# A change to a kernel

A Trainium2 kernel in raw Bass. Each change is traced through the code before it is run; then its result is given, and at the end why.

## The inputs

From the reference program:

~~~python
kernel_name = 'mk_conv_seq_d1_conv_nchw512_be1c3b'
_drawn_inputs = setup_inputs
def setup_inputs(seed: int = 0):
    np.random.seed(seed)
    _w = jnp.asarray
    def _rec_inputs():
        import jax
        import jax.numpy as jnp
        _gk = jax.random.key(seed)
        x = 7.22e-05 + 1 * jax.random.normal(jax.random.fold_in(_gk, 1), (16, 512, 32, 32), jnp.float32)
        return x
    x = _rec_inputs()
    def _L0_conv_setup():
        import jax, jax.numpy as jnp
        import numpy as np
        EPS_W = 0.0001
        EPS_PIX = 1e-08
        B_CONTRIB = 0.3
        def normalize_weight(w, eps=EPS_W):
            O = w.shape[0]
            fan_in = w.size // O
            wf = w.reshape(O, fan_in)
            n = jnp.linalg.norm(wf, axis=1, keepdims=True)
            alpha = np.float32(np.sqrt(1.0 / fan_in, dtype=np.float32))
            return (wf / (eps + alpha * n)).reshape(w.shape)
        def pixnorm(x, eps=EPS_PIX):
            return x / jnp.sqrt(jnp.mean(x * x, axis=-1, keepdims=True) + eps)
        key = jax.random.key(seed)
        k1, k2, k3 = jax.random.split(key, 3)
        B, C, H, W = (16, 512, 32, 32)
        x = jax.random.normal(k1, (B, C, H, W), dtype=jnp.float32)
        w_proj = jax.random.normal(k2, (3 * C, C, 1, 1), dtype=jnp.float32)
        w_out = jax.random.normal(k3, (C, C, 1, 1), dtype=jnp.float32)
        return {'x': x, 'w_proj': w_proj, 'w_out': w_out}
    _L0_conv_all = _L0_conv_setup()
    _L0_conv_in = {k: v for k, v in _L0_conv_all.items() if k in ('w_proj', 'w_out', )}
    del _L0_conv_all
    return {
        "x": x,
        "L0_conv_w_proj": _L0_conv_in["w_proj"],
        "L0_conv_w_out": _L0_conv_in["w_out"],
    }
def setup_inputs(seed=0):
    import zlib
    import numpy as np
    out = dict(_drawn_inputs(seed))
    spreads = {}
    factors = {}
    for name, (base, spread) in spreads.items():
        noise = np.random.default_rng([zlib.crc32(name.encode()), seed]).standard_normal(out[name].shape)
        drawn = base * np.exp(spread * noise) if base else spread * noise
        out[name] = jnp.asarray(drawn.astype(out[name].dtype))
    for name, factor in factors.items():
        out[name] = (out[name] * factor).astype(out[name].dtype)
    return out
~~~

## The kernel

This version passes the check below. Lines that stand in the diff are not repeated here, as marked.

~~~python
from contextlib import ExitStack
from math import sqrt
import numpy as np
import concourse.bass as bass
from concourse import mybir
F32 = mybir.dt.float32
F32R = mybir.dt.float32r
F16 = mybir.dt.float16
I32 = mybir.dt.int32
ACT = mybir.ActivationFunctionType
ALU = mybir.AluOpType
AX = mybir.AxisListType
P = 128
B, C, H, W = 16, 512, 32, 32
N = H * W
D = 64
HEADS = C // D
PAIRS = HEADS // 2
O3 = 3 * C
CT = C // P
NT = N // P
NH = 512
PAIR_O = 6 * D
EPS_W = 1e-4
EPS_PIX = 1e-8
B_CONTRIB = 0.3
A_C, B_C = np.float32(1.0 - B_CONTRIB), np.float32(B_CONTRIB)
DIV = float(np.sqrt(A_C * A_C + B_C * B_C, dtype=np.float32))
FAN_IN = float(np.sqrt(C, dtype=np.float32))
ALPHA = float(np.sqrt(1.0 / C, dtype=np.float32))
QK_SCALE = 1.0 / sqrt(sqrt(D))
QK_UP = 2.0 ** 10
V_UP = 2.0 ** 12
WO_UP = 2.0 ** 14
# ... lines 35 to 56 stand in the diff
    wp_in = w_proj.rearrange("(m p) c a b -> p m (c a b)", p=P)
    wo_in = w_out.rearrange("(m p) c a b -> p m (c a b)", p=P)
    WP_TILES, WO_TILES = O3 // P, C // P
    W_TILES = WP_TILES + WO_TILES
    W_GROUPS = W_TILES // 4
    with ExitStack() as ctx:
        def sb(name, shape, dt):
            return ctx.enter_context(nc.sbuf_tensor(name, shape, dt))
        def pb(name, shape, dt):
            return ctx.enter_context(nc.psum_tensor(name, shape, dt))
        def sem(name):
            return ctx.enter_context(nc.semaphore(name))
        wpT_hi = sb("wpT_hi", [P, CT, O3], F32R)
# ... lines 70 to 82 stand in the diff
        rs_unit = sb("rs_unit", [P, NT, 6], F32)
        qk_pair = sb("qk_pair", [P, NT, 2, 5 * D], F16)
        qkT = sb("qkT", [P, 2, 3, N], F16)
        VCOLS = 2 * D + 1
        v_pair = sb("v_pair", [P, 4, NT, VCOLS + 1], F16)
        e_tile = sb("e_tile", [P, 2, 2, NH], F32)
        probs = sb("probs", [P, 2, 2, NT, NH], F16)
# ... lines 90 to 102 stand in the diff
        ps_score = pb("ps_score", [P, 2, 2, NH], F32)
        ps_pv = pb("ps_pv", [P, 2, NH], F32)
        ps_proj = pb("ps_proj", [P, NH], F32)
        ps_aux = pb("ps_aux", [P, NH], F32)
        ps_aux16 = ps_aux[:, :].bitcast(F16)
        w_loaded = [sem(f"w_loaded{g}") for g in range(W_GROUPS)]
        ident_made = sem("ident_made")
        consts_set = sem("consts_set")
        w_squared = sem("w_squared")
        w_step = sem("w_step")
        w_scaled = sem("w_scaled")
        w_turned = sem("w_turned")
        w_high = sem("w_high")
        w_low = sem("w_low")
        x_loaded = [sem(f"x_loaded{i}") for i in range(2)]
        x_high = sem("x_high")
        x_split = sem("x_split")
        proj_done = sem("proj_done")
        squared = sem("squared")
        proj_copied = sem("proj_copied")
        reduced = sem("reduced")
        norm_step = sem("norm_step")
        scaled = sem("scaled")
        qk_high = sem("qk_high")
        v_high = sem("v_high")
        qk_low = sem("qk_low")
        v_low = sem("v_low")
        qk_turned = sem("qk_turned")
        qkT_copied = sem("qkT_copied")
# ... lines 132 to 137 stand in the diff
        pv_inverted = sem("pv_inverted")
        pv_added = sem("pv_added")
        res_scaled = sem("res_scaled")
        res_high = sem("res_high")
        res_low = sem("res_low")
        res_turned = sem("res_turned")
        resT_copied = sem("resT_copied")
        out_done = sem("out_done")
        x_res_loaded = [sem(f"x_res_loaded{i}") for i in range(2)]
        out_added = sem("out_added")
        out_scaled = sem("out_scaled")
        out_stored = [sem(f"out_stored{i}") for i in range(2)]
        def after(eng, semaphore, count):
            if isinstance(count, int) and count <= 0:
# ... lines 152 to 165 stand in the diff
                body(b)
            body(B - 1, nxt=False)
            body(B, cur=False, nxt=False)
# ... lines 169 to 179 stand in the diff
            def load_x(b, piece):
                n = 8 * b + piece
                after(sp, x_split, n - 1)
                sp.dma_start(x_raw[:, piece % 2, :],
                             x_in[bass.ds(b, 1), piece // 2, :, (piece % 2) * NH:(piece % 2 + 1) * NH]
                             .rearrange("a p n -> p (a n)")).then_inc(x_loaded[piece % 2], 16)
            def load_residual(b, k):
                after(sp, out_stored[k % 2], 16 * (4 * b + k // 2))
                sp.dma_start(x_res[:, k % 2, :],
                             x_in[bass.ds(b, 1), k // 2, :, (k % 2) * NH:(k % 2 + 1) * NH]
                             .rearrange("a p n -> p (a n)")).then_inc(x_res_loaded[k % 2], 16)
            def store(b, k):
                sp.wait_ge(out_scaled, 8 * b + k + 1)
                sp.dma_start(out_v[bass.ds(b, 1), k // 2, :, (k % 2) * NH:(k % 2 + 1) * NH]
                             .rearrange("a p n -> p (a n)"),
# ... lines 195 to 209 stand in the diff
                sp.dma_start(w_raw[:, 4 * g:4 * g + 4, :], src).then_inc(w_loaded[g], 16)
            timeline(sp, task)
            for i in range(2):
                sp.wait_ge(out_stored[i], 16 * 4 * B)
        @block.scalar
        def _(act):
            def square(b, n):
                act.wait_ge(proj_done, 32 * b + n + 1)
# ... lines 218 to 238 stand in the diff
                after(act, scores_done, 8 * (8 * b + h - 1))
                act.activation(qkT[:, h % 2, a, :], ps_aux16, ACT.Copy).then_inc(qkT_copied, 1)
            def exp(b, t):
                act.wait_ge(scores_done, SLOTS * b + t + 1)
# ... lines 243 to 248 stand in the diff
                act.activation(pv_low[:, t % 2, :], ps_pv[:, t % 2, D + 1:VCOLS], ACT.Copy) \
                    .then_inc(pv_low_copied, 1)
            def finish(b, k):
                act.wait_ge(out_added, 8 * b + k + 1)
# ... lines 253 to 275 stand in the diff
                    act.wait_ge(w_squared, m)
                act.activation(w_scratch, w_raw[:, m, :], ACT.Square,
                               accum_out=w_sumsq[:, m:m + 1]).then_inc(w_squared, 1)
            for m in range(W_TILES):
                act.wait_ge(w_turned, m + 1)
                turned = ps_score[:, m % 2, 0, :].rearrange("p (t o) -> p t o", o=P)
                if m < WP_TILES:
                    act.activation(wpT_hi[:, :, m * P:(m + 1) * P], turned, ACT.Copy).then_inc(w_high, 1)
                else:
                    o = (m - WP_TILES) * P
                    act.activation(woT_hi[:, :, o:o + P], turned, ACT.Copy, scale=WO_UP).then_inc(w_high, 1)
            act.wait_ge(consts_set, 4)
# ... lines 288 to 313 stand in the diff
            def reduce(b, n):
                dve.wait_ge(squared, 32 * b + n + 1)
                if n % NT == 0:
                    after(dve, norm_step, (RSQRT_STEPS + 2) * (4 * b + n // NT))
# ... lines 318 to 359 stand in the diff
            def add_low(b, t):
                it = t % 4
                if it == 0:
                    after(dve, res_low, 16 * b + t // 4)
                dve.wait_ge(pv_low_copied, SLOTS * b + t + 1)
                dve.reciprocal(inv_sum[:, it:it + 1], ps_pv[:, t % 2, D:D + 1]).then_inc(pv_inverted, 1)
                dve.tensor_tensor(pv_sum[:, it, :], ps_pv[:, t % 2, 0:D], pv_low[:, t % 2, :],
                                  ALU.add).then_inc(pv_added, 1)
            def split_res(b, u):
                h, half = u // 2, u % 2
                cols = slice((h % 2) * D, (h % 2 + 1) * D)
# ... lines 371 to 391 stand in the diff
                dve.scalar_tensor_tensor(out=x_res[:, k % 2, :], in0=ps_aux[:, :],
                                         scalar=float(B_C) / float(A_C) / (V_UP * WO_UP),
# ... lines 394 to 428 stand in the diff
            dve.memset(unit[:, :, 0:2], sqrt(D) * QK_SCALE * QK_UP).then_inc(consts_set, 1)
            dve.memset(unit[:, :, 2:3], sqrt(D) * V_UP).then_inc(consts_set, 1)
            dve.wait_ge(consts_set, 4)
# ... lines 432 to 439 stand in the diff
            dve.wait_ge(w_step, n + 2)
            dve.tensor_scalar(w_rs[:, :], w_rs[:, :], FAN_IN, None, ALU.mult).then_inc(w_step, 1)
            dve.wait_ge(w_step, n + 3)
            dve.reciprocal(w_rs[:, :], w_rs[:, :]).then_inc(w_step, 1)
            dve.wait_ge(w_step, n + 4)
            for m in range(W_TILES):
                dve.tensor_scalar(w_raw[:, m, :], w_raw[:, m, :], w_rs[:, m:m + 1], None,
                                  ALU.mult).then_inc(w_scaled, 1)
            for m in range(W_TILES):
                dve.wait_ge(w_high, m + 1)
                turned = ps_score[:, m % 2, 0, :].rearrange("p (t o) -> p t o", o=P)
                if m < WP_TILES:
                    cols = slice(m * P, (m + 1) * P)
                    dve.tensor_tensor(wpT_lo[:, :, cols], turned, wpT_hi[:, :, cols].bitcast(F32),
                                      ALU.subtract).then_inc(w_low, 1)
                else:
                    cols = slice((m - WP_TILES) * P, (m - WP_TILES + 1) * P)
                    dve.scalar_tensor_tensor(out=woT_lo[:, :, cols], in0=turned, scalar=WO_UP,
                                             in1=woT_hi[:, :, cols], op0=ALU.mult,
                                             op1=ALU.subtract).then_inc(w_low, 1)
            dve.wait_ge(w_turned, W_TILES)
# ... lines 461 to 486 stand in the diff
                    pe.wait_ge(copied, per * (b + e) + count)
            def turn_qk(b, m, s):
# ... lines 489 to 496 stand in the diff
                                      qk_pair[:, nt, h % 2, first:first + 2 * D], ident16[:, :])
                mm.then_inc(qk_turned, 1)
            def score(b, t):
                h, half, k = t // HEAD_SLOTS, t // UNIT_SLOTS % 2, t % UNIT_SLOTS
                if t % HEAD_SLOTS == 0:
                    pe.wait_ge(qkT_copied, 3 * (8 * b + h + 1))
                after(pe, exp_done, SLOTS * b + t - 1)
                q = qkT[:, h % 2, 0, half * NH:(half + 1) * NH]
                for jj in range(2):
                    keys = slice((2 * k + jj) * P, (2 * k + jj + 1) * P)
                    pe.matmul(ps_score[:, t % 2, jj, :], qkT[:, h % 2, 1, keys], q, start=True, stop=False)
                    mm = pe.matmul(ps_score[:, t % 2, jj, :], qkT[:, h % 2, 2, keys], q,
                                   start=False, stop=True)
                mm.then_inc(scores_done, 1)
            def attend(b, t):
                u, it = t // 4, t % 4
# ... lines 513 to 520 stand in the diff
                    parts = [(0, VCOLS), (1, D + 1)]
                    if jt == NT - 1:
                        parts.reverse()
                    for part, cols in parts:
                        mm = pe.matmul(ps_pv[:, t % 2, 0:cols], probs[:, u % 2, part, jt, queries],
                                       v_pair[:, h % 4, jt, 0:cols], start=(jt == 0 and part == 0),
                                       stop=(jt == NT - 1 and part == 0))
                mm.then_inc(pv_done, 1)
            def turn_res(b, m, s):
                p, part = m // 2, m % 2
# ... lines 531 to 576 stand in the diff
            pe.wait_ge(consts_set, 4)
            timeline(pe, task)
_INS = {"x": "x", "L0_conv_w_proj": "w_proj", "L0_conv_w_out": "w_out"}
def kernel(**inputs):
    import concourse.bacc as _bacc
    from concourse.bass_utils import run_bass_kernel_spmd as _run
    nc = _bacc.Bacc("TRN2", target_bir_lowering=False, num_devices=1)
    arrays, args = {}, []
    for name, short in _INS.items():
        a = np.ascontiguousarray(inputs[name])
        arrays[f"in_{short}"] = a
        args.append(nc.dram_tensor(f"in_{short}", a.shape, mybir.dt.from_np(a.dtype),
                                   kind="ExternalInput").ap())
    args.append(nc.dram_tensor("out_0", (B, C, H, W), F32, kind="ExternalOutput").ap())
    prepare_and_attend(nc, *args)
    r = _run(nc, [arrays], core_ids=[0])
    return r.results[0]["out_0"]
~~~

## The check

Each version is built for the chip and then run in the instruction-level simulator with its race detector on. The run must end, and the outputs must be finite and agree with the reference within bounds. A version can fail by a data race, a semaphore race, a deadlock, NaN or inf, wrong values, a read of memory that it has not written, or a refusal by the build. The simulator fills memory that was never written with NaN and refuses most reads of bytes that still belong to an earlier tile. The race detector takes semaphore waits and drains, with what follows from them, as order. Queue order serves between TensorE's matmuls and transposes, except in the row-tile case below; on another engine it does not order a compute instruction's write after an earlier compute instruction's read, whatever the distance. It also counts as data races, when nothing orders them, two engines on one PSUM bank and 32-partition quadrant, reads included; two matmuls from different row tiles of one tiling mode into one bank and quadrant; and two Pool instructions in which different Q7 cores both read or both write the same 16 partitions, the cores being counted from each operand's start partition. A wait on an engine's compute instruction covers its earlier compute instructions. Most reads of SBUF or PSUM bytes last written under another tensor's name are refused, padding included.

## Change 1, to the kernel above

~~~diff
--- before.py
+++ after.py
@@ -35,22 +35,36 @@
 PROB_SHIFT = 3.0
 RSQRT_SEED = 1597463007.0
 SLOTS = 64
+TICKS = 4
 UNIT_SLOTS = 4
 HEAD_SLOTS = 8
 PAIR_SLOTS = 16
-PROJ_AT = [PAIR_SLOTS * p - 24 + o for p in range(PAIRS) for o in (0, 1, 3, 4, 6, 7, 9, 10)]
-NORM_AT = [PAIR_SLOTS * p - 13 for p in range(PAIRS)]
-SCALE_AT = [PAIR_SLOTS * p - 12 + hh for p in range(PAIRS) for hh in range(2)]
-HIGH_AT = [PAIR_SLOTS * p - 11 + hh for p in range(PAIRS) for hh in range(2)]
-LOW_AT = [PAIR_SLOTS * p - 10 + hh for p in range(PAIRS) for hh in range(2)]
-TURN_QK_AT = [PAIR_SLOTS * p + o for p in range(PAIRS) for o in (-7, -5, -3, 1, 3, 5)]
+def ticks(*offsets):
+    return [round(TICKS * (PAIR_SLOTS * p + o)) for p in range(PAIRS) for o in offsets]
+SCORE, EXP, HIGH_P, LOW_P = 1, 2, 3, 3
 PV_LAG = 5
-RES_AT = [UNIT_SLOTS * u + PV_LAG + 3 for u in range(2 * HEADS)]
-TURN_RES_AT = [PAIR_SLOTS * p + 23 + o for p in range(PAIRS) for o in range(2)]
-OUT_AT = [SLOTS + o for o in (10, 12, 14, 15, 16, 18, 20, 22)]
-SPLIT_AT = [-29, -29, -28, -28, -27, -27, -26, -26]
-FIRST_SLOT = -32
-LAST_SLOT = SLOTS + 26
+ATTEND, COPY_LOW, ADD_LOW = 0, 1, 2
+ACT_HIGH = (3,)
+PROJ_STEP = 0.75
+PROJ_AT = ticks(*[-24 + 0.5 + PROJ_STEP * i for i in range(2 * NT)])
+PROJ_COPY_AT = [at + 2 for at in PROJ_AT[1::2]]
+REDUCE_AT = [at + 5 for at in PROJ_AT[1::2]]
+NORM_AT = ticks(-11.75, -11.25, -10.75)
+SCALE_AT = ticks(-10.25, -9.75, -7.5, -6.75)
+HIGH_AT = ticks(-9.5, -9, -6.25, -5.75)
+LOW_AT = ticks(-8.75, -8.25, -7.75, -5.5, -5, -4.5)
+TURN_QK_AT = ticks(-4, -3, -2, 0.5, 2, 3.5)
+COPY_QKT_AT = [at + 1 for at in TURN_QK_AT]
+SPLIT_RES_AT = [TICKS * (UNIT_SLOTS * u + PV_LAG + 3) + 3 for u in range(2 * HEADS)]
+TURN_RES_AT = [round(TICKS * o) for o in (27.25, 28, 39, 40, 55, 56, 70, 71)]
+COPY_RES_AT = [at + 1 for at in TURN_RES_AT]
+OUT_AT = [round(TICKS * (SLOTS + o)) for k in (8.5, 10.5, 15, 19.5, 21, 22.5, 24, 25.5) for o in (k, k + 0.5)]
+ADD_OUT_AT = [at + 3 for at in OUT_AT[1::2]]
+FINISH_AT = [at + 4 for at in ADD_OUT_AT]
+SPLIT_AT = [round(TICKS * o) for o in (-27, -26.5, -26, -25.5, -25, -24.75, -24.5, -24)]
+X_HIGH_AT = [at - 2 for at in SPLIT_AT]
+FIRST_TICK = -33 * TICKS
+LAST_TICK = (SLOTS + 30) * TICKS
 def prepare_and_attend(nc, x, w_proj, w_out, out):
     x_in = x.rearrange("b (t p) h w -> b t p (h w)", p=P)
     out_v = out.rearrange("b (t p) h w -> b t p (h w)", p=P)
@@ -70,13 +84,13 @@
         wpT_lo = sb("wpT_lo", [P, CT, O3], F32R)
         woT_hi = sb("woT_hi", [P, CT, C], F16)
         woT_lo = sb("woT_lo", [P, CT, C], F16)
-        ident32 = sb("ident32", [P, P], F32)
         ident16 = sb("ident16", [P, P], F16)
         x_raw = sb("x_raw", [P, 2, NH], F32)
         x_hi = sb("x_hi", [P, CT, N], F32R)
         x_lo = sb("x_lo", [P, CT, N], F32R)
         proj = sb("proj", [P, NT, PAIR_O], F32)
         squares = sb("squares", [P, 2, PAIR_O], F32)
+        ident32 = squares[:, 0, 0:P]
         sumsq = sb("sumsq", [P, NT, 6], F32)
         rs = sb("rs", [P, NT, 6], F32)
         rs_t = sb("rs_t", [P, NT, 6], F32)
@@ -90,13 +104,13 @@
         pv_low = sb("pv_low", [P, 2, D], F32)
         pv_sum = sb("pv_sum", [P, 4, D], F32)
         inv_sum = sb("inv_sum", [P, 4], F32)
-        res_pair = sb("res_pair", [P, 2, NT, 2 * D], F16)
+        res_pair = sb("res_pair", [P, 2, 2, NT, 2 * D], F16)
         resT = sb("resT", [P, 2, CT, N], F16)
         x_res = sb("x_res", [P, 2, NH], F32)
         shift = sb("shift", [P, 1], F32)
         w_sumsq = sb("w_sumsq", [P, W_TILES], F32)
         w_rs = sb("w_rs", [P, W_TILES], F32)
-        w_rs_t = sb("w_rs_t", [P, W_TILES], F32)
+        w_rs_t = e_tile[:, 1, 0, 0:W_TILES]
         w_raw = probs[:, :, :, :, :].rearrange("p a b j n -> p (a b j n)").bitcast(F32) \
             .rearrange("p (m c) -> p m c", c=C)
         w_scratch = e_tile[:, 0, 0, :]
@@ -132,6 +146,7 @@
         scores_done = sem("scores_done")
         exp_done = sem("exp_done")
         probs_high = sem("probs_high")
+        probs_high_act = sem("probs_high_act")
         probs_low = sem("probs_low")
         pv_done = sem("pv_done")
         pv_low_copied = sem("pv_low_copied")
@@ -152,14 +167,15 @@
                 return
             eng.wait_ge(semaphore, count)
         def timeline(eng, task):
+            span = SLOTS * TICKS
             def body(b, prev=True, cur=True, nxt=True):
-                for s in range(SLOTS):
-                    if prev and s + SLOTS <= LAST_SLOT:
-                        task(b - 1, s + SLOTS)
+                for s in range(span):
+                    if prev and s + span <= LAST_TICK:
+                        task(b - 1, s + span)
                     if cur:
                         task(b, s)
-                    if nxt and s - SLOTS >= FIRST_SLOT:
-                        task(b + 1, s - SLOTS)
+                    if nxt and s - span >= FIRST_TICK:
+                        task(b + 1, s - span)
             body(-1, prev=False, cur=False)
             body(0, prev=False)
             with eng.Fori(1, B - 1) as b:
@@ -169,11 +185,11 @@
         block = ctx.enter_context(nc.Block())
         @block.gpsimd
         def _(pool):
-            pool.memset(ident32[:, :], 0.0).then_inc(ident_made, 1)
+            pool.memset(ident32, 0.0).then_inc(ident_made, 1)
             pool.memset(ident16[:, :], 0.0).then_inc(ident_made, 1)
             pool.wait_ge(ident_made, 2)
-            for t in (ident32, ident16):
-                pool.affine_select(out=t[:, :], in_=t[:, :], compare_op=ALU.not_equal, fill=1.0, base=0,
+            for t in (ident32, ident16[:, :]):
+                pool.affine_select(out=t, in_=t, compare_op=ALU.not_equal, fill=1.0, base=0,
                                    pattern=[[-1, P]], channel_multiplier=1).then_inc(ident_made, 1)
         @block.sync
         def _(sp):
@@ -195,15 +211,15 @@
                              x_res[:, k % 2, :]).then_inc(out_stored[k % 2], 16)
             def task(b, s):
                 for piece, at in enumerate(SPLIT_AT):
-                    if at - 2 == s:
+                    if at - 2 * TICKS == s:
                         load_x(b, piece)
-                if s == OUT_AT[0] - 2:
+                if s == OUT_AT[0] - 4 * TICKS:
                     load_residual(b, 0)
                     load_residual(b, 1)
-                for k, at in enumerate(OUT_AT):
+                for k, at in enumerate(FINISH_AT):
                     if at + 1 == s:
                         store(b, k)
-                        if k + 2 < len(OUT_AT):
+                        if k + 2 < len(FINISH_AT):
                             load_residual(b, k + 2)
             for g in range(W_GROUPS):
                 src = wp_in[:, 4 * g:4 * g + 4, :] if 4 * g < WP_TILES else wo_in
@@ -218,21 +234,29 @@
                 after(act, reduced, 32 * b + n - 1)
                 act.activation(squares[:, n % 2, :], ps_proj[:, 0:PAIR_O], ACT.Square).then_inc(squared, 1)
             def copy_proj(b, n):
-                if n % NT == 0:
-                    after(act, qk_low, 8 * b + 2 * (n // NT))
-                    after(act, v_low, 8 * b + 2 * (n // NT))
+                if n % (NT // 2) == 0:
+                    done = 8 * b + n // (NT // 2) - 1
+                    after(act, qk_low, 2 * done)
+                    after(act, v_low, done)
                 act.activation(proj[:, n % NT, :], ps_proj[:, 0:PAIR_O], ACT.Copy).then_inc(proj_copied, 1)
-            def high(b, h):
-                hh = h % 2
-                act.wait_ge(scaled, 8 * b + h + 1)
-                after(act, qk_turned, 3 * (8 * b + h - 1))
-                src = proj[:, :, hh * 3 * D:(hh + 1) * 3 * D].rearrange("p n (g d) -> p n g d", d=D)
-                act.activation(qk_pair[:, :, hh, 0:D], src[:, :, 0, :], ACT.Copy).then_inc(qk_high, 1)
-                k_twice = qk_pair[:, :, hh, D:5 * D].rearrange("p n (e g d) -> p n e g d", g=2, d=D)
-                act.activation(k_twice[:, :, :, 1, :], src[:, :, 1:2, :].broadcast_to([P, NT, 2, D]),
-                               ACT.Copy).then_inc(qk_high, 1)
-                after(act, pv_done, 8 * (8 * b + h - 3))
-                act.activation(v_pair[:, h % 4, :, 0:D], src[:, :, 2, :], ACT.Copy).then_inc(v_high, 1)
+            def high(b, j, part):
+                p, tiles = j // 2, slice((j % 2) * NT // 2, (j % 2 + 1) * NT // 2)
+                src = proj[:, tiles, :].rearrange("p n (h g d) -> p n h g d", g=3, d=D)
+                dst = qk_pair[:, tiles, :, :]
+                if part == 0:
+                    act.wait_ge(scaled, 2 * (8 * b + j + 1))
+                    after(act, qk_turned, 6 * (4 * b + p))
+                    act.activation(dst[:, :, :, 0:D], src[:, :, :, 0, :], ACT.Copy).then_inc(qk_high, 1)
+                    after(act, pv_done, PAIR_SLOTS * (4 * b + p - 1))
+                    heads = slice(2 * (p % 2), 2 * (p % 2) + 2)
+                    act.activation(v_pair[:, heads, tiles, 0:D].rearrange("p h n d -> p n h d"),
+                                   src[:, :, :, 2, :], ACT.Copy).then_inc(v_high, 1)
+                else:
+                    for hh in range(2):
+                        twice = dst[:, :, hh, D:5 * D].rearrange("p n (e g d) -> p n e g d", g=2, d=D)
+                        act.activation(twice[:, :, :, 1, :],
+                                       src[:, :, hh, 1:2, :].broadcast_to([P, NT // 2, 2, D]),
+                                       ACT.Copy).then_inc(qk_high, 1)
             def copy_qkT(b, m):
                 h, a = m // 3, m % 3
                 act.wait_ge(qk_turned, 24 * b + m + 1)
@@ -243,6 +267,21 @@
                 after(act, probs_low, SLOTS * b + t - 1)
                 act.activation(e_tile[:, t % 2, :, :], ps_score[:, t % 2, :, :], ACT.Exp,
                                bias=shift[:, 0:1], scale=1.0 / (QK_UP * QK_UP)).then_inc(exp_done, 1)
+            def high_probs(b, t):
+                u, k = t // UNIT_SLOTS, t % UNIT_SLOTS
+                after(act, pv_done, UNIT_SLOTS * (16 * b + u - 1))
+                act.wait_ge(exp_done, SLOTS * b + t + 1)
+                act.activation(probs[:, u % 2, 0, 2 * k:2 * k + 2, :], e_tile[:, t % 2, :, :],
+                               ACT.Copy).then_inc(probs_high_act, 1)
+            def high_x(b, piece):
+                ct, half = piece // 2, slice((piece % 2) * NH, (piece % 2 + 1) * NH)
+                act.wait_ge(x_loaded[piece % 2], 16 * (4 * b + piece // 2 + 1))
+                after(act, proj_done, 32 * b)
+                act.activation(x_hi[:, ct, half], x_raw[:, piece % 2, :], ACT.Copy).then_inc(x_high, 1)
+            def copy_resT(b, m):
+                act.wait_ge(res_turned, 8 * b + m + 1)
+                after(act, out_done, 8 * b)
+                act.activation(resT[:, m % 2, m // 2, :], ps_aux16, ACT.Copy).then_inc(resT_copied, 1)
             def copy_low(b, t):
                 act.wait_ge(pv_done, SLOTS * b + t + 1)
                 after(act, pv_added, SLOTS * b + t - 1)
@@ -253,23 +292,32 @@
                 act.activation(x_res[:, k % 2, :], x_res[:, k % 2, :], ACT.Copy,
                                scale=float(A_C) / DIV).then_inc(out_scaled, 1)
             def task(b, s):
-                if 0 <= s - PV_LAG < SLOTS:
-                    copy_low(b, s - PV_LAG)
-                if 0 <= s < SLOTS:
-                    exp(b, s)
-                for n, at in enumerate(PROJ_AT):
+                slot, tick = divmod(s, TICKS)
+                if 0 <= slot - PV_LAG < SLOTS and tick == COPY_LOW:
+                    copy_low(b, slot - PV_LAG)
+                if 0 <= slot < SLOTS and tick == EXP:
+                    exp(b, slot)
+                if 0 <= slot < SLOTS and tick == HIGH_P and slot % UNIT_SLOTS in ACT_HIGH:
+                    high_probs(b, slot)
+                for n, at in enumerate(PROJ_COPY_AT):
                     if at == s:
                         square(b, n)
                         copy_proj(b, n)
-                for h, at in enumerate(HIGH_AT):
-                    if at == s:
-                        high(b, h)
-                for m, at in enumerate(TURN_QK_AT):
+                for j, at in enumerate(HIGH_AT):
+                    if at == s:
+                        high(b, j // 2, j % 2)
+                for m, at in enumerate(COPY_QKT_AT):
                     if at == s:
                         copy_qkT(b, m)
-                for k, at in enumerate(OUT_AT):
-                    if at + 1 == s:
+                for m, at in enumerate(COPY_RES_AT):
+                    if at == s:
+                        copy_resT(b, m)
+                for k, at in enumerate(FINISH_AT):
+                    if at == s:
                         finish(b, k)
+                for piece, at in enumerate(X_HIGH_AT):
+                    if at == s:
+                        high_x(b, piece)
             for m in range(W_TILES):
                 act.wait_ge(w_loaded[m // 4], 16)
                 if m:
@@ -288,26 +336,23 @@
             timeline(act, task)
         @block.vector
         def _(dve):
-            def rsqrt(y, a, t, step, done):
+            def rsqrt_seed(y, a, step):
                 dve.tensor_scalar(y.bitcast(I32), a.bitcast(I32), -0.5, RSQRT_SEED, ALU.mult, ALU.add) \
                    .then_inc(step, 1)
-                for i in range(4):
+            def rsqrt_newton(y, a, t, step, done, first, end):
+                for i in range(first, end):
+                    dve.wait_ge(step, done + 3 * i)
+                    dve.tensor_tensor(t, y, y, ALU.mult).then_inc(step, 1)
                     dve.wait_ge(step, done + 3 * i + 1)
-                    dve.tensor_tensor(t, y, y, ALU.mult).then_inc(step, 1)
-                    dve.wait_ge(step, done + 3 * i + 2)
                     dve.scalar_tensor_tensor(out=t, in0=t, scalar=-0.5, in1=a, op0=ALU.mult,
                                              op1=ALU.mult).then_inc(step, 1)
-                    dve.wait_ge(step, done + 3 * i + 3)
+                    dve.wait_ge(step, done + 3 * i + 2)
                     dve.scalar_tensor_tensor(out=y, in0=t, scalar=1.5, in1=y, op0=ALU.add,
                                              op1=ALU.mult).then_inc(step, 1)
-                dve.wait_ge(step, done + 13)
             RSQRT_STEPS = 13
             def split_x(b, piece):
                 n = 8 * b + piece
                 ct, half = piece // 2, slice((piece % 2) * NH, (piece % 2 + 1) * NH)
-                dve.wait_ge(x_loaded[piece % 2], 16 * (4 * b + piece // 2 + 1))
-                after(dve, proj_done, 32 * b)
-                dve.tensor_copy(x_hi[:, ct, half], x_raw[:, piece % 2, :]).then_inc(x_high, 1)
                 dve.wait_ge(x_high, n + 1)
                 dve.tensor_tensor(x_lo[:, ct, half], x_raw[:, piece % 2, :],
                                   x_hi[:, ct, half].bitcast(F32), ALU.subtract).then_inc(x_split, 1)
@@ -318,42 +363,57 @@
                 dve.tensor_reduce(sumsq[:, n % NT, :],
                                   squares[:, n % 2, :].rearrange("p (g d) -> p g d", d=D), AX.X,
                                   ALU.add).then_inc(reduced, 1)
-            def norms(b, p):
-                dve.wait_ge(reduced, 32 * b + NT * (p + 1))
-                after(dve, scaled, 8 * b + 2 * p)
+            def norms(b, p, part):
                 done = (RSQRT_STEPS + 2) * (4 * b + p)
-                dve.tensor_scalar(sumsq[:, :, :], sumsq[:, :, :], D * EPS_PIX, None, ALU.add) \
-                   .then_inc(norm_step, 1)
-                dve.wait_ge(norm_step, done + 1)
-                rsqrt(rs[:, :, :], sumsq[:, :, :], rs_t[:, :, :], norm_step, done + 1)
-                dve.tensor_tensor(rs[:, :, :], rs[:, :, :], rs_unit[:, :, :], ALU.mult).then_inc(norm_step, 1)
-            def scale(b, h):
-                p, hh = h // 2, h % 2
+                if part == 0:
+                    dve.wait_ge(reduced, 32 * b + NT * (p + 1))
+                    after(dve, scaled, 4 * (4 * b + p))
+                    dve.tensor_scalar(sumsq[:, :, :], sumsq[:, :, :], D * EPS_PIX, None, ALU.add) \
+                       .then_inc(norm_step, 1)
+                    dve.wait_ge(norm_step, done + 1)
+                    rsqrt_seed(rs[:, :, :], sumsq[:, :, :], norm_step)
+                    rsqrt_newton(rs[:, :, :], sumsq[:, :, :], rs_t[:, :, :], norm_step, done + 2, 0, 1)
+                elif part == 1:
+                    rsqrt_newton(rs[:, :, :], sumsq[:, :, :], rs_t[:, :, :], norm_step, done + 2, 1, 3)
+                else:
+                    rsqrt_newton(rs[:, :, :], sumsq[:, :, :], rs_t[:, :, :], norm_step, done + 2, 3, 4)
+                    dve.wait_ge(norm_step, done + RSQRT_STEPS + 1)
+                    dve.tensor_tensor(rs[:, :, :], rs[:, :, :], rs_unit[:, :, :], ALU.mult) \
+                       .then_inc(norm_step, 1)
+            def scale(b, j):
+                p, tiles = j // 4, slice(2 * (j % 4), 2 * (j % 4) + 2)
                 dve.wait_ge(proj_copied, 32 * b + NT * (p + 1))
                 dve.wait_ge(norm_step, (RSQRT_STEPS + 2) * (4 * b + p + 1))
-                v = proj[:, :, hh * 3 * D:(hh + 1) * 3 * D].rearrange("p n (g d) -> p n g d", d=D)
-                r = rs[:, :, hh * 3:(hh + 1) * 3].unsqueeze(3).broadcast_to([P, NT, 3, D])
+                v = proj[:, tiles, :].rearrange("p n (g d) -> p n g d", d=D)
+                r = rs[:, tiles, :].unsqueeze(3).broadcast_to([P, 2, 6, D])
                 dve.tensor_tensor(v, v, r, ALU.mult).then_inc(scaled, 1)
-            def low(b, h):
-                hh = h % 2
-                src = proj[:, :, hh * 3 * D:(hh + 1) * 3 * D].rearrange("p n (g d) -> p n g d", d=D)
-                dst = qk_pair[:, :, hh, 0:4 * D].rearrange("p n (g e d) -> p n g e d", e=2, d=D)
-                dve.wait_ge(qk_high, 2 * (8 * b + h + 1))
-                dve.tensor_tensor(dst[:, :, :, 1, :], src[:, :, 0:2, :], dst[:, :, :, 0, :],
-                                  ALU.subtract).then_inc(qk_low, 1)
-                dve.wait_ge(v_high, 8 * b + h + 1)
-                dve.tensor_tensor(v_pair[:, h % 4, :, D + 1:VCOLS], src[:, :, 2, :],
-                                  v_pair[:, h % 4, :, 0:D], ALU.subtract).then_inc(v_low, 1)
+            def low(b, j, part):
+                p, tiles = j // 2, slice((j % 2) * NT // 2, (j % 2 + 1) * NT // 2)
+                src = proj[:, tiles, :].rearrange("p n (h g d) -> p n h g d", g=3, d=D)
+                if part < 2:
+                    dst = qk_pair[:, tiles, part, 0:4 * D].rearrange("p n (g e d) -> p n g e d", e=2, d=D)
+                    dve.wait_ge(qk_high, 3 * (8 * b + j + 1))
+                    dve.tensor_tensor(dst[:, :, :, 1, :], src[:, :, part, 0:2, :], dst[:, :, :, 0, :],
+                                      ALU.subtract).then_inc(qk_low, 1)
+                else:
+                    heads = slice(2 * (p % 2), 2 * (p % 2) + 2)
+                    dve.wait_ge(v_high, 8 * b + j + 1)
+                    v = v_pair[:, heads, tiles, :].rearrange("p h n d -> p n h d")
+                    dve.tensor_tensor(v[:, :, :, D + 1:VCOLS], src[:, :, :, 2, :], v[:, :, :, 0:D],
+                                      ALU.subtract).then_inc(v_low, 1)
+            dve_high = [k for k in range(UNIT_SLOTS) if k not in ACT_HIGH]
             def split_probs_high(b, t):
                 u, k = t // UNIT_SLOTS, t % UNIT_SLOTS
                 dve.wait_ge(exp_done, SLOTS * b + t + 1)
-                if k == 0:
-                    after(dve, pv_done, UNIT_SLOTS * (16 * b + u - 1))
+                after(dve, pv_done, UNIT_SLOTS * (16 * b + u - 1))
                 dve.tensor_copy(probs[:, u % 2, 0, 2 * k:2 * k + 2, :], e_tile[:, t % 2, :, :]) \
                    .then_inc(probs_high, 1)
             def split_probs_low(b, t):
                 u, k = t // UNIT_SLOTS, t % UNIT_SLOTS
-                dve.wait_ge(probs_high, SLOTS * b + t + 1)
+                if k in ACT_HIGH:
+                    dve.wait_ge(probs_high_act, len(ACT_HIGH) * (16 * b + u) + ACT_HIGH.index(k) + 1)
+                else:
+                    dve.wait_ge(probs_high, len(dve_high) * (16 * b + u) + dve_high.index(k) + 1)
                 dve.tensor_tensor(probs[:, u % 2, 1, 2 * k:2 * k + 2, :], e_tile[:, t % 2, :, :],
                                   probs[:, u % 2, 0, 2 * k:2 * k + 2, :], ALU.subtract) \
                    .then_inc(probs_low, 1)
@@ -371,21 +431,17 @@
                 dve.wait_ge(pv_added, 4 * (16 * b + u + 1))
                 dve.wait_ge(pv_inverted, 4 * (16 * b + u + 1))
                 if u % 4 == 0:
-                    after(dve, res_turned, 2 * (4 * b + u // 4))
+                    after(dve, res_turned, 2 * (4 * b + u // 4 - 1))
                 dve.tensor_tensor(pv_sum[:, :, :], pv_sum[:, :, :],
                                   inv_sum[:, :].unsqueeze(2).broadcast_to([P, 4, D]),
                                   ALU.mult).then_inc(res_scaled, 1)
                 dve.wait_ge(res_scaled, 16 * b + u + 1)
-                dve.tensor_copy(res_pair[:, 0, 4 * half:4 * half + 4, cols], pv_sum[:, :, :]) \
+                dve.tensor_copy(res_pair[:, u // 4 % 2, 0, 4 * half:4 * half + 4, cols], pv_sum[:, :, :]) \
                    .then_inc(res_high, 1)
                 dve.wait_ge(res_high, 16 * b + u + 1)
-                dve.tensor_tensor(res_pair[:, 1, 4 * half:4 * half + 4, cols], pv_sum[:, :, :],
-                                  res_pair[:, 0, 4 * half:4 * half + 4, cols],
+                dve.tensor_tensor(res_pair[:, u // 4 % 2, 1, 4 * half:4 * half + 4, cols], pv_sum[:, :, :],
+                                  res_pair[:, u // 4 % 2, 0, 4 * half:4 * half + 4, cols],
                                   ALU.subtract).then_inc(res_low, 1)
-            def copy_resT(b, m):
-                dve.wait_ge(res_turned, 8 * b + m + 1)
-                after(dve, out_done, 8 * b)
-                dve.tensor_copy(resT[:, m % 2, m // 2, :], ps_aux16).then_inc(resT_copied, 1)
             def add_out(b, k):
                 dve.wait_ge(out_done, 8 * b + k + 1)
                 dve.wait_ge(x_res_loaded[k % 2], 16 * (4 * b + k // 2 + 1))
@@ -394,35 +450,34 @@
                                          in1=x_res[:, k % 2, :], op0=ALU.mult,
                                          op1=ALU.add).then_inc(out_added, 1)
             def task(b, s):
-                if 0 <= s - PV_LAG < SLOTS:
-                    add_low(b, s - PV_LAG)
-                if 0 <= s < SLOTS:
-                    split_probs_high(b, s)
-                    split_probs_low(b, s)
-                for n, at in enumerate(PROJ_AT):
+                slot, tick = divmod(s, TICKS)
+                for n, at in enumerate(REDUCE_AT):
                     if at == s:
                         reduce(b, n)
-                for p, at in enumerate(NORM_AT):
-                    if at == s:
-                        norms(b, p)
-                for h, at in enumerate(SCALE_AT):
-                    if at == s:
-                        scale(b, h)
-                for h, at in enumerate(LOW_AT):
-                    if at == s:
-                        low(b, h)
-                for u, at in enumerate(RES_AT):
-                    if at == s:
-                        split_res(b, u)
-                for m, at in enumerate(TURN_RES_AT):
-                    if at == s:
-                        copy_resT(b, m)
-                for k, at in enumerate(OUT_AT):
+                for j, at in enumerate(NORM_AT):
+                    if at == s:
+                        norms(b, j // 3, j % 3)
+                for j, at in enumerate(SCALE_AT):
+                    if at == s:
+                        scale(b, j)
+                for j, at in enumerate(LOW_AT):
+                    if at == s:
+                        low(b, j // 3, j % 3)
+                for k, at in enumerate(ADD_OUT_AT):
                     if at == s:
                         add_out(b, k)
                 for piece, at in enumerate(SPLIT_AT):
                     if at == s:
                         split_x(b, piece)
+                if 0 <= slot - PV_LAG < SLOTS and tick == ADD_LOW:
+                    add_low(b, slot - PV_LAG)
+                for u, at in enumerate(SPLIT_RES_AT):
+                    if at == s:
+                        split_res(b, u)
+                if 0 <= slot < SLOTS and tick == HIGH_P and slot % UNIT_SLOTS not in ACT_HIGH:
+                    split_probs_high(b, slot)
+                if 0 <= slot < SLOTS and tick == LOW_P:
+                    split_probs_low(b, slot)
             dve.memset(v_pair[:, :, :, D:D + 1], 1.0).then_inc(consts_set, 1)
             dve.memset(shift[:, :], PROB_SHIFT).then_inc(consts_set, 1)
             unit = rs_unit[:, :, :].rearrange("p n (h g) -> p (n h) g", g=3)
@@ -432,8 +487,10 @@
             dve.wait_ge(w_squared, W_TILES)
             dve.tensor_scalar(w_sumsq[:, :], w_sumsq[:, :], 1e-30, None, ALU.max).then_inc(w_step, 1)
             dve.wait_ge(w_step, 1)
-            rsqrt(w_rs[:, :], w_sumsq[:, :], w_rs_t[:, :], w_step, 1)
+            rsqrt_seed(w_rs[:, :], w_sumsq[:, :], w_step)
+            rsqrt_newton(w_rs[:, :], w_sumsq[:, :], w_rs_t, w_step, 2, 0, 4)
             n = 1 + RSQRT_STEPS
+            dve.wait_ge(w_step, n)
             dve.tensor_tensor(w_rs[:, :], w_rs[:, :], w_sumsq[:, :], ALU.mult).then_inc(w_step, 1)
             dve.wait_ge(w_step, n + 1)
             dve.tensor_scalar(w_rs[:, :], w_rs[:, :], ALPHA, EPS_W, ALU.mult, ALU.add).then_inc(w_step, 1)
@@ -461,26 +518,28 @@
             timeline(dve, task)
         @block.tensor
         def _(pe):
-            def project(b, n):
+            def project(b, n, part):
                 p, nt = n // NT, n % NT
-                if n == 0:
+                if n == 0 and part == 0:
                     pe.wait_ge(x_split, 8 * (b + 1))
-                after(pe, proj_copied, 32 * b + n)
+                if part == 0:
+                    after(pe, proj_copied, 32 * b + n)
                 pix, cols = slice(nt * P, (nt + 1) * P), slice(p * PAIR_O, (p + 1) * PAIR_O)
-                for ct in range(CT):
+                for ct in range(part * CT // 2, (part + 1) * CT // 2):
                     pe.matmul(ps_proj[:, 0:PAIR_O], x_hi[:, ct, pix], wpT_hi[:, ct, cols],
                               start=(ct == 0), stop=False)
                     pe.matmul(ps_proj[:, 0:PAIR_O], x_hi[:, ct, pix], wpT_lo[:, ct, cols],
                               start=False, stop=False)
                     mm = pe.matmul(ps_proj[:, 0:PAIR_O], x_lo[:, ct, pix], wpT_hi[:, ct, cols],
                                    start=False, stop=(ct == CT - 1))
-                mm.then_inc(proj_done, 1)
+                if part == 1:
+                    mm.then_inc(proj_done, 1)
             def aux_free(b, s):
                 users = [(at, qkT_copied, 24, m + 1) for m, at in enumerate(TURN_QK_AT)]
                 users += [(at, resT_copied, 8, m + 1) for m, at in enumerate(TURN_RES_AT)]
-                users += [(at, out_added, 8, k + 1) for k, at in enumerate(OUT_AT)]
-                past = [(at + SLOTS * e, copied, per, count, e) for at, copied, per, count in users
-                        for e in (-1, 0, 1) if at + SLOTS * e < s
+                users += [(at, out_added, 8, k + 1) for k, at in enumerate(OUT_AT[0::2])]
+                past = [(at + SLOTS * TICKS * e, copied, per, count, e) for at, copied, per, count in users
+                        for e in (-1, 0, 1) if at + SLOTS * TICKS * e < s
                         and not (isinstance(b, int) and not 0 <= b + e < B)]
                 if past:
                     at, copied, per, count, e = max(past, key=lambda u: u[0])
@@ -489,8 +548,8 @@
                 h, a = m // 3, m % 3
                 first = (0, 2 * D, 3 * D)[a]
                 if a == 0:
-                    pe.wait_ge(qk_high, 2 * (8 * b + h + 1))
-                    pe.wait_ge(qk_low, 8 * b + h + 1)
+                    pe.wait_ge(qk_high, 6 * (4 * b + h // 2 + 1))
+                    pe.wait_ge(qk_low, 4 * (4 * b + h // 2 + 1))
                 aux_free(b, s)
                 for nt in range(NT):
                     mm = pe.transpose(ps_aux16[:, nt * P:(nt + 1) * P],
@@ -513,8 +572,8 @@
                 h = u // 2
                 if it == 0:
                     pe.wait_ge(probs_low, 4 * (16 * b + u + 1))
-                    pe.wait_ge(v_high, 8 * b + h + 1)
-                    pe.wait_ge(v_low, 8 * b + h + 1)
+                    pe.wait_ge(v_high, 2 * (4 * b + h // 2 + 1))
+                    pe.wait_ge(v_low, 2 * (4 * b + h // 2 + 1))
                 after(pe, pv_added, SLOTS * b + t - 1)
                 queries = slice(it * P, (it + 1) * P)
                 for jt in range(NT):
@@ -531,46 +590,49 @@
                 pe.wait_ge(res_low, 16 * b + 4 * (p + 1))
                 aux_free(b, s)
                 for it in range(NT):
-                    mm = pe.transpose(ps_aux16[:, it * P:(it + 1) * P], res_pair[:, part, it, :],
+                    mm = pe.transpose(ps_aux16[:, it * P:(it + 1) * P], res_pair[:, p % 2, part, it, :],
                                       ident16[:, :])
                 mm.then_inc(res_turned, 1)
-            def project_out(b, k, s):
-                if k == 0:
+            def project_out(b, k, part, s):
+                if k == 0 and part == 0:
                     pe.wait_ge(resT_copied, 8 * (b + 1))
-                aux_free(b, s)
+                if part == 0:
+                    aux_free(b, s)
                 rows, pix = slice((k // 2) * P, (k // 2 + 1) * P), slice((k % 2) * NH, (k % 2 + 1) * NH)
-                for ct in range(CT):
+                for ct in range(part * CT // 2, (part + 1) * CT // 2):
                     pe.matmul(ps_aux[:, :], woT_hi[:, ct, rows], resT[:, 0, ct, pix],
                               start=(ct == 0), stop=False)
                     pe.matmul(ps_aux[:, :], woT_hi[:, ct, rows], resT[:, 1, ct, pix],
                               start=False, stop=False)
                     mm = pe.matmul(ps_aux[:, :], woT_lo[:, ct, rows], resT[:, 0, ct, pix],
                                    start=False, stop=(ct == CT - 1))
-                mm.then_inc(out_done, 1)
+                if part == 1:
+                    mm.then_inc(out_done, 1)
             def task(b, s):
-                if 0 <= s - PV_LAG < SLOTS:
-                    attend(b, s - PV_LAG)
-                if 0 <= s < SLOTS:
-                    score(b, s)
-                for n, at in enumerate(PROJ_AT):
-                    if at == s:
-                        project(b, n)
+                slot, tick = divmod(s, TICKS)
+                if 0 <= slot - PV_LAG < SLOTS and tick == ATTEND:
+                    attend(b, slot - PV_LAG)
+                if 0 <= slot < SLOTS and tick == SCORE:
+                    score(b, slot)
+                for j, at in enumerate(PROJ_AT):
+                    if at == s:
+                        project(b, j // 2, j % 2)
                 for m, at in enumerate(TURN_QK_AT):
                     if at == s:
                         turn_qk(b, m, s)
                 for m, at in enumerate(TURN_RES_AT):
                     if at == s:
                         turn_res(b, m, s)
-                for k, at in enumerate(OUT_AT):
-                    if at == s:
-                        project_out(b, k, s)
+                for j, at in enumerate(OUT_AT):
+                    if at == s:
+                        project_out(b, j // 2, j % 2, s)
             pe.wait_ge(ident_made, 4)
             for m in range(W_TILES):
                 pe.wait_ge(w_scaled, m + 1)
                 after(pe, w_low, m - 1)
                 for ct in range(CT):
                     mm = pe.transpose(ps_score[:, m % 2, 0, ct * P:(ct + 1) * P],
-                                      w_raw[:, m, ct * P:(ct + 1) * P], ident32[:, :])
+                                      w_raw[:, m, ct * P:(ct + 1) * P], ident32)
                 mm.then_inc(w_turned, 1)
             pe.wait_ge(w_high, W_TILES)
             pe.wait_ge(w_low, W_TILES)
~~~

### Trace

1. Hunks in order.
- Constants: four ticks per slot, new schedule lists (PROJ_AT, PROJ_COPY_AT, REDUCE_AT, NORM_AT, SCALE_AT and others).
- Buffers: `ident32` becomes `squares[:, 0, 0:P]`; `w_rs_t` becomes `e_tile[:, 1, 0, 0:W_TILES]`; `res_pair` gains a factor of two; semaphore `probs_high_act` is added.
- `timeline`: a span of SLOTS * TICKS = 256.
- Pool: identity APs. SP: new load and store ticks.
- ACT: `copy_proj` waits; `high` by halves and parts; new `high_probs`, `high_x`, `copy_resT`.
- DVE: `rsqrt` split into seed and newton; `norms` in three parts; `scale`, `low` regrouped; x_hi and resT copies moved away; task reordered.
- PE: `project` and `project_out` in two parts; waits on qk_high, qk_low, v_high, v_low rescaled; `res_pair` indexed by pair.

2. Identity in `squares`. Pool's memset and affine_select write the bytes under `squares`, and PE does `pe.wait_ge(ident_made, 4)` before its weight transposes. The first overwrite is `square(0, 0)`, behind `act.wait_ge(proj_done, 32 * b + n + 1)`. That PE completion covers the earlier transposes, so the identity is not lost too soon.

3. `w_rs_t` in `e_tile`. Squares scratch uses `e_tile[:, 0, 0, :]`, and `w_rs_t` uses index 1, so the two are disjoint. Its first use, `tensor_tensor(t, y, y, ...)`, writes before any read. The first exp into index 1 needs scores_done, which comes after PE's w_scaled waits and therefore after the weight Newton steps.

4. Does the rsqrt count still match? Weights: the max gives w_step 1 and the seed gives 2. Newton with done = 2 waits 2, 3, 4 on its first trip, then 5, 8, 11 as bases, and ends at 14. `n = 1 + RSQRT_STEPS` is 14, and the added `dve.wait_ge(w_step, n)` replaces the wait removed from the old helper. Norms: the eps add gives done+1, the seed done+2, four Newton trips done+14; the wait `done + RSQRT_STEPS + 1` is done+14, and the final multiply gives done+15, which matches RSQRT_STEPS + 2. The counts agree.

5. The x split. SPLIT_AT is -108, -106, -104, -102, -100, -99, -98, -96, with X_HIGH_AT two ticks earlier. `high_x` on ACT waits x_loaded and increments x_high; `split_x` waits `x_high, n + 1`, so the moved x_loaded wait is inherited through ACT. The reload of piece n waits x_split n - 1, which finishes piece n - 2 in the same slot. Each engine reaches its piece in ascending order, so startup proceeds.

6. Projection ticks, worked for p = 0. NT = 1024 / 128 = 8, so `range(2 * NT)` gives i = 0..15.
- PROJ_AT[i] = 4 * (-23.5 + 0.75 i) = -94 + 3i: -94, -91, ..., -52, -49.
- The odd entries are -91, -85, -79, -73, -67, -61, -55, -49.
- PROJ_COPY_AT, at +2: -89, ..., -53, -47.
- REDUCE_AT, at +5: -86, -80, -74, -68, -62, -56, -50, -44.
So `reduce(b, 6)` is issued by DVE at tick -50 and `reduce(b, 7)` at tick -44.

7. Norm ticks: `NORM_AT = ticks(-11.75, -11.25, -10.75)` gives -47, -45, -43 for p = 0. Can part 0 at tick -47 meet its wait? It begins with `dve.wait_ge(reduced, 32 * b + NT * (p + 1))`, which for b = 0, p = 0 is 8. The printed increment of `reduced` is `ALU.add).then_inc(reduced, 1)` in `reduce`, on DVE itself. By tick -47, n = 0..6 have been issued, seven increments. The eighth stands at tick -44.

8. Could the program order differ from the tick order? `timeline` runs `for s in range(span)` ascending; in `body(-1, prev=False, cur=False)` only `task(b + 1, s - span)` is called, for -132..-1. Tick -47 is therefore emitted before -44. Inside one tick reduce comes before norms, but these are different ticks. The Trainium skill's page on PSUM says VectorE's queue is strict FIFO, so the later reduce cannot pass a norms instruction whose wait is unmet. The semaphore is at 7, the wait asks for 8, and the only supplier sits behind it in the same queue.

9. Do the rounding or the middle pairs alter this? Every product is an exact integer: 4 * -11.75 = -47 and 4 * -12.25 = -49. Each further pair adds 64 to both lists, giving reduce 7 at 20 against norm at 17 for p = 1, and 148 against 145 for p = 3. The inversion is the same in every pair, and the first pair of image 0 already reaches it.

10. Does the supply side reach seven? `square(0, 0)` needs proj_done 1, with PE part 1 at -91. `square` for n waits reduced n - 1, and PE waits proj_copied n. For n = 7 ACT needs reduced 6, which is available; `copy_proj` for n = 4 has done = 0 and its waits are skipped. So ACT fills `squared` to 8, and only DVE's reduce is missing. After that ACT's `square(0, 8)` at tick -25 waits `reduced >= 7`, which is met, but the scaled wait in `high` at tick -38 never is, so ACT stops there. PE then stops in its turn.

11. Remaining places, briefly. `high` part 0 waits scaled 2(8b + j + 1), matching four scales per pair. qk_high counts three per half (one q, two k), six per pair, as PE asks. qk_low is two per half and v_low one. probs_high counts three per unit and probs_high_act one, as `split_probs_low` asks. New APs such as [P, 4, 2, 64] and [P, 2, 6, 64] have three free dims on ACT or DVE, with the broadcast as an input only. Nothing in these lines is refused by a stated rule. `res_pair` grows by 2 * 8 * 128 * 2 = 4096 bytes per partition; `ident32` returns 512 bytes and `w_rs_t` a little. The exact total is left open.

12. Weighing. No earlier data race appears in the weight phase or the first seven projections. The stall on `reduced` is certain on every schedule, since it lies in one engine's own program order. The expected result is a deadlock: DVE waits in `norms(0, 0, 0)` for 8 with `reduced` at 7, and the other engines pile up behind it.

Verdict before the run: it deadlocks (chance of passing: 3 in 100).

### Result

The version deadlocked.

~~~text
DeadlockException: Deadlock detected!
simulate(): machine quiescent with 56 timeline(s) still parked — deadlock:
  core 0 I-14115: parked on SemWait { wait: SyncWait { sync_type: semaphore, id: 96, ant_name: Some("barrier_Pool_Activation_PE_DVE_SP_gather"), wait_mode: sem_ge_imm, wait_value: Some(4), wait_reg: None }, receive_overhead_ns: 8 }
  core 0 I-3281: parked on SemWait { wait: SyncWait { sync_type: semaphore, id: 119, ant_name: Some("reduced"), wait_mode: sem_ge_imm, wait_value: Some(8), wait_reg: None }, receive_overhead_ns: 7 }
  core 0 I-465: parked on SemWait { wait: SyncWait { sync_type: semaphore, id: 121, ant_name: Some("scaled"), wait_mode: sem_ge_imm, wait_value: Some(2), wait_reg: None }, receive_overhead_ns: 8 }
[cut]
~~~

## Trying a fix

Steps 7 and 8 found it: I-3281 is DVE's wait for `reduced` 8, and I-465 is ACT's for `scaled` 2, downstream; the message is cut. `NORM_AT` needs tick -44 or later. Two more order slips, on `ps_aux`: `TURN_QK_AT` meets `TURN_RES_AT` at 112 and `OUT_AT` at 78 (334).

~~~diff
--- before.py
+++ after.py
@@ -50,12 +50,12 @@
 PROJ_COPY_AT = [at + 2 for at in PROJ_AT[1::2]]
 REDUCE_AT = [at + 5 for at in PROJ_AT[1::2]]
-NORM_AT = ticks(-11.75, -11.25, -10.75)
+NORM_AT = ticks(-11, -10.75, -10.5)
 SCALE_AT = ticks(-10.25, -9.75, -7.5, -6.75)
 HIGH_AT = ticks(-9.5, -9, -6.25, -5.75)
 LOW_AT = ticks(-8.75, -8.25, -7.75, -5.5, -5, -4.5)
-TURN_QK_AT = ticks(-4, -3, -2, 0.5, 2, 3.5)
+TURN_QK_AT = ticks(-4, -3, -2, 0.5, 2, 3)
 COPY_QKT_AT = [at + 1 for at in TURN_QK_AT]
 SPLIT_RES_AT = [TICKS * (UNIT_SLOTS * u + PV_LAG + 3) + 3 for u in range(2 * HEADS)]
-TURN_RES_AT = [round(TICKS * o) for o in (27.25, 28, 39, 40, 55, 56, 70, 71)]
+TURN_RES_AT = [round(TICKS * o) for o in (27.25, 31, 39, 40, 55, 56, 70, 71)]
 COPY_RES_AT = [at + 1 for at in TURN_RES_AT]
 OUT_AT = [round(TICKS * (SLOTS + o)) for k in (8.5, 10.5, 15, 19.5, 21, 22.5, 24, 25.5) for o in (k, k + 0.5)]
~~~

Norm parts at -44, -43, -42 follow `reduce` 7, emitted first in tick -44, and precede `scale` at -41. `aux_free` sees only strictly earlier users, so equal ticks let a transpose overwrite `ps_aux` uncopied or inside an output sum. Ticks 76 and 124 avoid every other user, and their copies at 77 and 125 precede the next users at 78 and 130. Counts and space stay unchanged. The remaining risk is a hidden race in the regrouped code or a left-out line. Chance of passing: 85 in 100.

The patched version passed the check.

The pass confirms that norms part 0 at tick -44 meets its wait once `reduce` 7 stands before it; the patched version was not run on a chip. The patch cures the deadlock by reordering, with no new wait, and moves norms part 0 three ticks later. The two `ps_aux` moves rest on the printed arithmetic: no run tested either clash alone.

## Why change 1 failed

The rule comes from the code and the Trainium skill's page on PSUM: VectorE's queue is strict FIFO, so a wait cannot be met by a later instruction of its own queue. Before the change, the reduces followed `PROJ_AT`, whose last slot for the first pair, -14, came before that pair's norms at -13. A chip would hang too; the skill's page on hangs names unsatisfiable semaphore waits as a cause. Not run there.

The clashes on `ps_aux` have a rule of their own, read from the code. `aux_free` waits for the latest user with a tick strictly below `s`, so two users at one tick leave the second without a wait for the first one's copy. At 334 the earlier image's `project_out` part 0 is emitted first, so the next image's transpose overwrites its open sum. A user at a tick strictly between the two parts would instead deadlock: `aux_free` would wait for an `out_added` that needs part 1, which stands behind it in PE's queue. Before the change, no two users shared a slot and `project_out` was one call.

The trace in hindsight. Steps 7 and 8 decided it.

Step 10 is false in its order: "After that ACT's `square(0, 8)` at tick -25 waits `reduced >= 7`, which is met". `HIGH_AT` gives -38 for the first `high`, before -25, so ACT parks on `scaled` and never reaches `square(0, 8)`. The cause does not depend on this.

Steps 6 and 9 recount correctly. Step 11 went over the remaining places without comparing the ticks of the `ps_aux` users, and so missed the clashes at 112 and 78. It left the space total open; the failing version was built and simulated, which settles that it fits.

To carry over. When a change gives the stages of one engine separate schedule lists, compute for each wait the tick of the last increment it counts; if the same in-order engine supplies it, that tick must come before the wait, or in the same tick the task must call it first. Then list all users of each shared buffer, images overlapped, and look for equal ticks and for users inside a split accumulation.
